# A change to a kernel

A Trainium2 kernel in raw Bass. Each change is traced through the code before it is run; then its result is given, and at the end why.

## The inputs

From the reference program:

~~~python
kernel_name = 'mk_hybrid_d1_jaxref_r8_3f8856'
~~~

The reference program's inputs, by name, type and shape:

~~~text
L0_attn_a_x: float32 [2, 1024, 128]
L0_attn_a_norm_w: float32 [128]
L0_attn_a_in_proj_w: float32 [512, 128]
L0_attn_a_conv_w: float32 [256, 1, 4]
L0_attn_a_conv_b: float32 [256]
L0_attn_a_x_proj_w: float32 [40, 256]
L0_attn_a_dt_proj_w: float32 [256, 8]
L0_attn_a_dt_proj_b: float32 [256]
L0_attn_a_A_log: float32 [256, 16]
L0_attn_a_D: float32 [256]
L0_attn_a_out_proj_w: float32 [128, 256]
L0_attn_b_norm_w: float32 [128]
L0_attn_b_in_proj_w: float32 [772, 128]
L0_attn_b_conv_w: float32 [512, 4]
L0_attn_b_conv_b: float32 [512]
L0_attn_b_dt_bias: float32 [4]
L0_attn_b_A_log: float32 [4]
L0_attn_b_D: float32 [4]
L0_attn_b_ssm_norm_w: float32 [256]
L0_attn_b_out_proj_w: float32 [128, 256]
L0_attn_b_post_norm_w: float32 [128]
L0_attn_b_gate_w: float32 [384, 128]
L0_attn_b_up_w: float32 [384, 128]
L0_attn_b_down_w: float32 [128, 384]
L0_ffn_gate_weight: float32 [8, 128]
L0_ffn_shared_gate_up: float32 [1876, 128]
L0_ffn_shared_down: float32 [128, 938]
L0_ffn_experts_gate_up: float32 [8, 1876, 128]
L0_ffn_experts_down: float32 [8, 128, 938]
~~~

## The kernel

This version passes the check below. Parts that the changes do not touch are left out, as marked.

~~~python
import itertools
from contextlib import ExitStack
import numpy as np
import concourse.bass as bass
from concourse import mybir
F32 = mybir.dt.float32
F32R = mybir.dt.float32r
I32 = mybir.dt.int32
ALU = mybir.AluOpType
ACT = mybir.ActivationFunctionType
AX = mybir.AxisListType
P = 128
BATCH, SEQ = 2, 1024
T = BATCH * SEQ
CH = 512
NCH = T // CH
DI = 256
FT = DI // P
TAPS = 4
NST = 16
RANK = 8
PADC = 4
PADDED = SEQ + PADC
EXPERTS = 8
INTER = 938
# ... lines 26 to 29 left out
GW = 2 * INTER
TOP = 2
TT = T // P
TILES = NI + 1
RING = 3
GATHERS = 8
SLOT_TILES = (TOP * T + EXPERTS * (P - 1)) // P
HALVES = (INTER // 2 + 1, INTER // 2 - 1)
# ... lines 38 to 40 left out
VA_NORM, VA_CB, VA_DTB, VA_D, VA_ALOG = 0, 1, 3, 5, 7
VB_NORM, VB_POST, VB_SSM, VB_CB, VB_D = 39, 40, 41, 43, 47
VA_TAPS, VB_TAPS = 49, 57
NV = 73
class Core:
    def __init__(self, nc, ctx):
        self.nc, self.ctx = nc, ctx
    def sb(self, name, shape, dt=F32, ctx=None):
        return (ctx or self.ctx).enter_context(self.nc.sbuf_tensor(name, shape, dt))
# ... lines 50 to 52 left out
        return self.sb(name, shape, F32, ctx=ctx), rounded
    def sem(self, name, ctx=None):
        return (ctx or self.ctx).enter_context(self.nc.semaphore(name))
def cols(c):
    return slice(c * CH, (c + 1) * CH)
def load_stage(k, d):
    nc = k.nc
    k.x = k.sb("x", [P, T])
    k.xn = k.sb("xn", [P, T])
    k.vec = k.sb("vec", [P, NV])
    k.ones = k.sb("ones", [P, P])
    k.eye = k.sb("eye", [P, P])
    k.half = k.sb("half", [P, P])
    k.eps = k.sb("eps", [P, 4])
    k.ps = k.ctx.enter_context(nc.psum_tensor("ps", [P, 8, CH], F32))
# ... lines 68 to 86 left out
    with nc.Block() as block:
        @block.sync
        def _(sp):
            for c in range(NCH):
                sp.dma_start(k.x[:, cols(c)], d["xT"][:, cols(c)]).then_inc(k.x_loaded[c], 16)
            sp.dma_start(k.vec[:, :], d["vec"]).then_inc(k.vec_loaded, 16)
            sp.dma_start(k.eye[:, :], d["eye"]).then_inc(k.eye_loaded, 16)
            sp.dma_start(k.fc[:, :], d["fc"].partition_broadcast(P)).then_inc(k.eye_loaded, 16)
            sp.dma_start(k.places[:, :], d["places"]).then_inc(k.eye_loaded, 16)
            sp.dma_start(k.masks[:, :, :], d["masks"]).then_inc(k.eye_loaded, 16)
            sp.dma_start(k.w_gate[:, :], d["w_gateF"]).then_inc(k.eye_loaded, 16)
        @block.gpsimd
        def _(pool):
            nc.gpsimd.memset(k.one[:, :], 1.0)
            nc.gpsimd.memset(k.raw_gu[:, 1, 2 * NI * P + TAIL:2 * NI * P + UT], 0.0)\
                .then_inc(k.gap_zero, 1)
        @block.vector
        def _(dve):
            nc.vector.memset(k.ones[:, :], 1.0 / P)
            nc.vector.memset(k.half[:, :], 1.0 / DI)
            for i, eps in enumerate((1e-5, 1e-5 * 1e-5 / (1.0 + 1e-5), 1e-5 * 1e-6 / (1.0 + 1e-6), 1e-6)):
                last = nc.vector.memset(k.eps[:, i:i + 1], eps)
            last.then_inc(k.eps_set, 1)
# ... lines 110 to 136 left out
class Norm:
    def __init__(self, k, tag, sem, sq_at, joint_at, plain_at, place, small, loaded=None):
# ... lines 139 to 141 left out
        self.centred, self.squared, self.var_ready, self.joint_log, self.plain_log, self.joint_ready, self.plain_ready, \
            self.kept, self.scaled, self.normed = [sem(f"{tag}_{n}") for n in (
# ... lines 144 to 159 left out
    def of_scalar(self, act):
# ... lines 161 to 168 left out
        for c in range(NCH):
# ... lines 170 to 172 left out
            nc.scalar.activation(self.plain_at(c), k.ps[:, self.VAR + c, :], ACT.Ln, bias=k.eps[:, 0:1])\
                .then_inc(self.plain_log, 1)
        for c in range(NCH):
            act.wait_ge(self.joint_log, c + 1)
            nc.scalar.activation(self.joint_at(c), self.joint_at(c), ACT.Exp, scale=-0.5).then_inc(self.joint_ready, 1)
        for c in range(NCH):
            act.wait_ge(self.plain_log, c + 1)
            nc.scalar.activation(self.plain_at(c), self.plain_at(c), ACT.Exp, scale=-0.5).then_inc(self.plain_ready, 1)
    def keep_centred(self, dve):
        k, nc = self.k, self.nc
        for c in range(NCH):
            dve.wait_ge(self.squared, c + 1)
            nc.vector.tensor_copy(k.xn[:, cols(c)], k.ps[:, self.CENT + c, :]).then_inc(self.kept, 1)
    def scale(self, dve):
        k, nc = self.k, self.nc
        for c in range(NCH):
            dve.wait_ge(self.joint_ready, c + 1)
            nc.vector.tensor_tensor(self.place(c), k.ps[:, self.CENT + c, :], self.joint_at(c), ALU.mult)\
                .then_inc(self.scaled, 1)
    def of_pool(self, pool):
        k, nc = self.k, self.nc
        for c in range(NCH):
            pool.wait_ge(self.kept, c + 1)
            pool.wait_ge(self.plain_ready, c + 1)
# ... lines 197 to 238 stand in the diff
            sp.dma_start(w_dt[32:40, :], d["w_dtA"]).then_inc(w_loaded, 16)
# ... lines 240 to 333 stand in the diff
            dve.wait_ge(taps_loaded, 16)
            dve.wait_ge(w_loaded, 16 * 4)
            dve.wait_ge(k.vec_loaded, 16)
# ... lines 337 to 551 stand in the diff
    stage, counters = ExitStack(), ExitStack()
    sb = lambda name, shape, dt=F32: k.sb(f"{tag}_{name}", shape, dt, ctx=stage)
    spent = []
    def sems(names):
        made = [k.sem(f"{tag}_{n}", counters) for n in names.split()]
        spent.extend(made)
        return made
    raw_ring, ring = k.twin(tag + "_ring", [P, RING, EW], stage)
    x_hi, x_lo = [sb(n, [P, T], F32R) for n in ("x_hi", "x_lo")]
# ... lines 561 to 563 left out
    rows, lane_rows = k.twin(tag + "_rows", [P, SLOT_TILES, P], stage)
# ... lines 565 to 584 left out
    PAIRS, SLOTS = TOP * TT, SLOT_TILES + 1
# ... lines 586 to 589 left out
    both = rows[:, 0:PAIRS, :].rearrange("p (a t) m -> p a t m", a=TOP)
    x_loaded = k.gathered
    def gathered(j):
        before = len(range(j % GATHERS, SLOT_TILES, GATHERS))
        return 16 * (j // GATHERS + 1 + which * before)
    w_loaded = sems(" ".join(f"w_loaded{b}" for b in range(RING)))
# ... lines 596 to 610 left out
    G, R, XT = 0, 6, 5
    UPS = (2, 3, 7)
    SUMS = (4, 5, 4, 4)
    LAST = (5, 6, 0, 1)
    XB, TR, Y2 = 4, 5, 7
    NQ = NCH * TILES
    L = EXPERTS
    N = TT * EXPERTS
    FOUND = 3 * N
    at = L + TT
# ... lines 621 to 643 left out
    with stage, nc.Block() as block:
        @block.sync
        def _(sp):
# ... lines 647 to 665 left out
            for n in range(RING + 1, EXPERTS + 1):
                at = 2 * SLOT_TILES + n - RING
                first = sp.value_load(table[0:1, at:at + 1], min_val=1, max_val=SLOT_TILES)
# ... lines 669 to 683 left out
        def _(pool):
            def split_expert(n):
                place = (n - 1) % RING
                high, low, dn = ring[:, place, 0:GW], ring[:, place, GW:2 * GW], down_of(ring, place)
                raw, raw_dn = raw_ring[:, place, GW:2 * GW], down_of(raw_ring, place)
# ... lines 689 to 724 left out
        def _(pe):
# ... lines 726 to 734 left out
            def logits_of(c):
                pe.wait_ge(normed, c + 1)
                for t in range(4 * c, 4 * c + 4):
                    last = nc.tensor.matmul(ps[:, R, t * EXPERTS:(t + 1) * EXPERTS], k.xn[:, t * P:(t + 1) * P],
                                            k.w_gate[:, :], start=True, stop=True)
                last.then_inc(logits_ready, 1)
            def turn_tokens(c):
                if c:
                    pe.wait_ge(tokens_copied, c)
                for t in range(4):
                    last = nc.tensor.transpose(ps[:, XT, t * P:(t + 1) * P],
# ... lines 746 to 1191 left out
            def add(c):
                done = (c + 1) * TILES
                dve.wait_ge(summed, done if done <= NPRE else done + SLOT_TILES)
                nc.vector.tensor_tensor(k.x[:, cols(c)], k.x[:, cols(c)], ps[:, SUMS[c], :], ALU.add)\
                    .then_inc(x_added, 1)
# ... lines 1197 to 1265 left out
def mixer_b_stage(k, d, spent):
    nc, ps = k.nc, k.ps
    stage = ExitStack()
    sb = lambda name, shape, dt=F32: k.sb("b_" + name, shape, dt, ctx=stage)
    sem = lambda name: k.sem("b_" + name)
    HEADS, HD = 4, 64
# ... lines 1272 to 1274 left out
    DTW = 2 * DI + 2 * P
# ... lines 1276 to 1278 left out
    sz, x_split = k.twin("b_sz", [P, FT, T], stage)
    y = sb("y", [P, FT, T])
    xp = sb("xp", [P, T])
    raw_b = sb("raw_b", [P, T])
    shifted = sb("shifted", [P, 2, SEQ])
    w_in = sb("w_in", [P, DTW + HEADS])
    w_out = sb("w_out", [P, FT, P])
# ... lines 1286 to 1288 left out
    neg_a = sb("neg_a", [P, HEADS])
# ... lines 1290 to 1294 left out
    x_dt, x_end, state = [sb(n, [P, 2, HEADS, HD]) for n in ("x_dt", "x_end", "state")]
# ... lines 1296 to 1300 left out
    gate = sb("gate", [P, 2, CH])
# ... lines 1302 to 1304 left out
        x_end_ready, y_summed, ds_ready, kept_ready, state_ready, yd_ready, yz_ready, squared, ms_ready, ms_saved = \
# ... lines 1306 to 1313 left out
        low_ready, tile_summed, x_added = [sem("m_" + n) for n in (
            "out_ready log_done rms_ready out_scaled res_done x_folded n_squared n_ready n_log n_done scaled_in high_x "
            "low_x mlp_loaded mlp_weighed mlp_high mlp_ready g_ready u_ready gate_done prod_done high_ready "
            "low_ready tile_summed x_added").split()]
    norm = Norm(k, "nb", sem, sq_at=lambda c: bc[:, 1, cols(c)], joint_at=lambda c: y[:, 0, cols(c)],
                plain_at=lambda c: y[:, 1, cols(c)], place=lambda c: xp[:, cols(c)], small=k.eps[:, 2:3])
    CHANNELS = (3, 0, 1)
    RAW_BANK = (0, 2, 6)
    ROT = 4
    Y, S, M, D, F, E, TR = 0, 2, 3, 4, 5, 6, 7
    OUT, N, G, O = 4, 0, 4, 0
# ... lines 1325 to 1342 left out
    with stage, nc.Block() as block:
        @block.sync
        def _(sp):
            sp.dma_start(w_in[:, :], d["w_inB"]).then_inc(loaded, 16)
            sp.dma_start(head_rows[:, :, :].rearrange("p a b -> p (a b)"), d["headsB"].partition_broadcast(P))\
                .then_inc(loaded, 16)
            sp.dma_start(w_out[:, :, :], d["w_outB"]).then_inc(loaded, 16)
            sp.dma_start(w_raw[:, 0:2 * MT * P], d["w_guB"]).then_inc(mlp_loaded, 16)
            sp.dma_start(w_raw[:, 2 * MT * P:], d["w_dnB"]).then_inc(mlp_loaded, 16)
            for used in spent:
                sp.sem_clear(used)
# ... lines 1354 to 1566 left out
            def save(g):
                act.wait_ge(ms_ready, g + 1)
                nc.scalar.activation(rms[:, g, :], ps[:, M, :], ACT.Copy).then_inc(ms_saved, 1)
# ... lines 1570 to 1659 left out
        def _(pool):
            def convolve(b):
                at = slice(b * SEQ, (b + 1) * SEQ)
# ... lines 1663 to 1711 left out
        def _(dve):
            def convolve(i, b):
                j, at = CHANNELS[i], slice(b * SEQ, (b + 1) * SEQ)
                out, raw = conv_of(j)[:, at], raw_at(i)
                before = (b * len(CHANNELS) + i) * TAPS
                dve.wait_ge(raw_ready[i], 2 * b + 2)
                nc.vector.tensor_scalar(out, raw, tap(j, 0), None, ALU.mult).then_inc(conv_step, 1)
                for s in range(1, TAPS):
                    dve.wait_ge(conv_step, before + s)
                    nc.vector.scalar_tensor_tensor(out=out[:, s:], in0=raw[:, 0:SEQ - s], scalar=tap(j, s),
                                                   in1=out[:, s:], op0=ALU.mult, op1=ALU.add).then_inc(conv_step, 1)
            def dt_bias():
                dve.wait_ge(dt_ready, 1)
                nc.vector.tensor_tensor(dt[:, :, :], ps[:, ROT + NCH % 2, 0:TT * HEADS].rearrange("p (t h) -> p t h", h=HEADS),
                                        head_rows[:, 0, :].unsqueeze(1).to_broadcast([P, TT, HEADS]), ALU.add)\
                    .then_inc(dt_step, 1)
# ... lines 1728 to 1827 left out
            for c in range(NCH):
                dve.wait_ge(out_ready, c + 1)
# ... lines 1830 to 1832 left out
                nc.vector.tensor_tensor(k.xn[:, cols(c)], k.xn[:, cols(c)], ps[:, OUT + c, :], ALU.add).then_inc(res_done, 1)
            def scale_in(c):
                dve.wait_ge(n_done, c + 1)
                nc.vector.tensor_tensor(xp[:, cols(c)], k.xn[:, cols(c)], raw_b[:, cols(c)], ALU.mult).then_inc(scaled_in, 1)
# ... lines 1837 to 1842 left out
            for q in range(NQ):
                dve.wait_ge(gate_done, q + 1)
                dve.wait_ge(u_ready, q + 1)
# ... lines 1846 to 1855 left out
def build(nc, d, out):
    ctx = ExitStack()
    with ctx:
# ... lines 1859 to 1865 left out
        g_counters, _ = ffn_stage(k, d, 1, "g", [], out)
        g_counters.close()
def layout(i):
    a = lambda n: np.asarray(i[n])
    col = lambda v: a(v).reshape(-1, P).T
    vec = [col("L0_attn_a_norm_w"), col("L0_attn_a_conv_b"), col("L0_attn_a_dt_proj_b"), col("L0_attn_a_D"),
           a("L0_attn_a_A_log").reshape(FT, P, NST).transpose(1, 0, 2).reshape(P, FT * NST),
           col("L0_attn_b_norm_w"), col("L0_attn_b_post_norm_w"), col("L0_attn_b_ssm_norm_w"),
           col("L0_attn_b_conv_b"), np.repeat(a("L0_attn_b_D"), 64).reshape(FT, P).T,
           a("L0_attn_a_conv_w").reshape(FT, P, TAPS).transpose(1, 0, 2).reshape(P, FT * TAPS),
           a("L0_attn_b_conv_w").reshape(4, P, TAPS).transpose(1, 0, 2).reshape(P, 4 * TAPS)]
    xw = a("L0_attn_a_x_proj_w")
    order = np.concatenate([xw[RANK:], xw[:RANK]])
    m = {
# ... lines 1880 to 1886 stand in the diff
        "w_outA": a("L0_attn_a_out_proj_w").T.reshape(FT, P, P).transpose(1, 0, 2),
    }
    w = a("L0_attn_b_in_proj_w")
    m["w_inB"] = w.T
    m["headsB"] = np.concatenate([a("L0_attn_b_dt_bias"), a("L0_attn_b_A_log")])
    m["w_outB"] = a("L0_attn_b_out_proj_w").T.reshape(FT, P, P).transpose(1, 0, 2)
    m["masks"] = np.stack([np.triu(np.ones((P, P), np.float32)), np.tril(np.ones((P, P), np.float32), -1)], axis=1)
    m["w_guB"] = np.concatenate([a("L0_attn_b_gate_w"), a("L0_attn_b_up_w")]).T
    m["w_dnB"] = a("L0_attn_b_down_w").T.reshape(3, P, P).transpose(1, 0, 2).reshape(P, 3 * P)
# ... lines 1896 to 1925 left out
~~~

## The check

Each version is built for the chip and then run in the instruction-level simulator with its race detector on. The run must end, and the outputs must be finite and agree with the reference within bounds. A version can fail by a data race, a semaphore race, a deadlock, NaN or inf, wrong values, a read of memory that it has not written, or a refusal by the build. The simulator fills memory that was never written with NaN and refuses most reads of bytes that still belong to an earlier tile.

## Change 1, to the kernel above

~~~diff
--- before.py
+++ after.py
@@ -197,42 +197,57 @@
             nc.gpsimd.tensor_tensor(k.xn[:, cols(c)], k.xn[:, cols(c)], self.plain_at(c), ALU.mult)\
                 .then_inc(self.normed, 1)
 def mixer_a_stage(k, d):
-    nc = k.nc
+    nc, ps = k.nc, k.ps
     stage = ExitStack()
     sb = lambda name, shape, dt=F32: k.sb("a_" + name, shape, dt, ctx=stage)
     counters, spent = ExitStack(), []
     def sem(name):
         spent.append(k.sem("a_" + name, counters))
         return spent[-1]
+    STEPS = NST * FT
+    DEPTH = 4
     w_in = sb("w_in", [P, 2 * DI])
-    w_tap = sb("w_tap", [P, TAPS, P])
-    taps = sb("taps", [P, TAPS, P])
-    raw = sb("raw", [P, BATCH, PADDED])
+    w_tap = sb("w_tap", [P, FT, TAPS, P])
+    taps = sb("taps", [P, FT, TAPS, P])
     w_x = sb("w_x", [P, FT, 40])
     w_dt = sb("w_dt", [40, DI])
     w_out = sb("w_out", [P, FT, P])
+    skip = sb("skip", [P, FT, P])
     xp = sb("xp", [P, BATCH, PADDED])
     neg_a = sb("neg_a", [P, FT, NST])
     u, sz, delta, du = [sb(n, [P, FT, T]) for n in ("u", "sz", "delta", "du")]
     sel = sb("sel", [64, 32, P], F32R)
     rows = sb("rows", [64, T], F32R)
-    sel_set, folded = sem("sel_set"), sem("folded")
     dt_row = sb("dt_row", [40, T])
-    ps = k.ps
-    w_loaded, taps_loaded, pad_zero, taps_ready, xz_ready, bank_read, conv_step, u_ready, bc_ready, high_done, \
-        rows_done, dt_ready, \
-        pre_ready, abs_done, exp_done, log_done, delta_ready, du_ready, a_ready = [sem(n) for n in (
-            "w_loaded taps_loaded pad_zero taps_ready xz_ready bank_read conv_step u_ready bc_ready high_done "
-            "rows_done dt_ready "
-            "pre_ready abs_done exp_done log_done delta_ready du_ready a_ready").split()]
+    decayed_in = sb("b_u", [P, DEPTH, CH])
+    h = sb("h", [P, DEPTH, CH])
+    hc = sb("hc", [P, DEPTH, CH])
+    c_sb = sb("c_sb", [P, 2, CH])
+    state = sb("state", [P, STEPS])
+    yz = sb("yz", [P, FT, CH])
+    Y, B, O, C, A = 0, 2, 3, 4, 5
+    NA = 3
+    w_loaded, taps_loaded, pad_zero, folded, taps_ready, skip_ready, sel_set, a_ready, first_ready, first_read, o_ready, \
+        o_read, u_ready, rows_high, dt_kept, rows_done, rest_done, exp_done, log_done, delta_ready, du_ready, \
+        z_ready, b_ready, c_ready, c_copied, decay_ready, bu_ready, scanned, saved, hc_ready, y_added, yz_ready, \
+        x_folded = [sem(n) for n in (
+            "w_loaded taps_loaded pad_zero folded taps_ready skip_ready sel_set a_ready first_ready first_read o_ready "
+            "o_read u_ready rows_high dt_kept rows_done rest_done exp_done log_done delta_ready du_ready "
+            "z_ready b_ready c_ready c_copied decay_ready bu_ready scanned saved hc_ready y_added yz_ready "
+            "x_folded").split()]
     norm = Norm(k, "na", sem, sq_at=lambda c: delta[:, 0, cols(c)], joint_at=lambda c: du[:, 0, cols(c)],
                 plain_at=lambda c: du[:, 1, cols(c)],
                 place=lambda c: xp[:, c // 2, PADC + (c % 2) * CH:PADC + (c % 2 + 1) * CH], small=k.eps[:, 1:2],
                 loaded=k.x_loaded)
-    with nc.Block() as block:
+    TAPS0, TAPS1, PROJECT, XPROJ, DT0, DT1, Z0, Z1 = range(8)
+    USES = [[TAPS0, TAPS1, XPROJ, DT0, DT1, Z0, Z1], [TAPS0, TAPS1, PROJECT, XPROJ, DT0, DT1, Z0, Z1],
+            [TAPS0, TAPS1, PROJECT, XPROJ, DT0, DT1, Z0, Z1], [PROJECT], [PROJECT]]
+    def use(g, what):
+        return sum(len(v) for v in USES[:g]) + USES[g].index(what)
+    with stage, nc.Block() as block:
         @block.sync
         def _(sp):
-            sp.dma_start(taps[:, :, :].rearrange("p a b -> p (a b)"), d["tapsA"].partition_broadcast(P))\
+            sp.dma_start(taps[:, :, :, :].rearrange("p f a b -> p (f a b)"), d["tapsA"].partition_broadcast(P))\
                 .then_inc(taps_loaded, 16)
             sp.dma_start(w_in[:, :], d["w_inA"]).then_inc(w_loaded, 16)
             sp.dma_start(w_x[:, :, :], d["w_xA"]).then_inc(w_loaded, 16)
@@ -240,94 +255,282 @@
             sp.dma_start(w_out[:, :, :], d["w_outA"]).then_inc(w_loaded, 16)
             load_shared(k, d, sp)
             sp.dma_start(k.xn_rows[0:1, :], d["eye"][0:1, :]).then_inc(k.first_row, 16)
-        @block.gpsimd
-        def _(pool):
-            nc.gpsimd.memset(xp[:, :, 0:PADC], 0.0).then_inc(pad_zero, 1)
-            nc.gpsimd.memset(raw[:, :, 0:PADC], 0.0).then_inc(pad_zero, 1)
-            norm.of_pool(pool)
         @block.tensor
         def _(pe):
-            def in_proj(c):
+            def convolution(c, f, bank):
                 b, t0 = divmod(c * CH, SEQ)
-                pe.wait_ge(norm.scaled, c + 1)
-                for j in range(2 * FT):
-                    n = c * 2 * FT + j
-                    if n >= 4:
-                        pe.wait_ge(bank_read, n - 3)
-                    if j == 1:
-                        for tap in range(TAPS):
-                            off = PADC + t0 - (TAPS - 1) + tap
-                            last = nc.tensor.matmul(ps[:, n % 4, :], w_tap[:, tap, :],
-                                                    xp[:, b, off:off + CH], start=(tap == 0), stop=(tap == TAPS - 1))
-                    else:
-                        last = nc.tensor.matmul(ps[:, n % 4, :], w_in[:, j * P:(j + 1) * P],
-                                                xp[:, b, PADC + t0:PADC + t0 + CH], start=True, stop=True)
-                    last.then_inc(xz_ready, 1)
-            def x_proj(c):
-                pe.wait_ge(bank_read, c * 2 * FT + 2)
-                pe.wait_ge(u_ready, c + 1)
-                if c >= 1:
-                    pe.wait_ge(rows_done, c)
+                for tap in range(TAPS):
+                    off = PADC + t0 - (TAPS - 1) + tap
+                    last = nc.tensor.matmul(ps[:, bank, :], w_tap[:, f, tap, :], xp[:, b, off:off + CH],
+                                            start=(tap == 0), stop=(tap == TAPS - 1))
+                return last
+            def z_of(c, f, bank):
+                b, t0 = divmod(c * CH, SEQ)
+                return nc.tensor.matmul(ps[:, bank, :], w_in[:, DI + f * P:DI + (f + 1) * P],
+                                        xp[:, b, PADC + t0:PADC + t0 + CH], start=True, stop=True)
+            def u_done(c):
+                if c:
+                    pe.wait_ge(u_ready, c)
+                else:
+                    pe.wait_ge(first_read, FT)
+            def x_proj(c, bank):
+                u_done(c)
                 for f in range(FT):
-                    last = nc.tensor.matmul(ps[0:40, 4, :], w_x[:, f, :], u[:, f, cols(c)],
+                    last = nc.tensor.matmul(ps[0:40, bank, :], w_x[:, f, :], u[:, f, cols(c)],
                                             start=(f == 0), stop=(f == FT - 1))
-                last.then_inc(bc_ready, 1)
-            def dt_proj(c):
-                pe.wait_ge(rows_done, c + 1)
+                return last
+            def dt_proj(c, f, bank):
+                pe.wait_ge(dt_kept, c + 1)
+                return nc.tensor.matmul(ps[:, bank, :], w_dt[32:40, f * P:(f + 1) * P], dt_row[32:40, cols(c)],
+                                        start=True, stop=True)
+            def project(g, bank):
+                pe.wait_ge(yz_ready, (g + 1) * FT)
                 for f in range(FT):
-                    n = c * FT + f
-                    if n >= 2:
-                        pe.wait_ge(pre_ready, n - 1)
-                    nc.tensor.matmul(ps[:, 5 + n % 2, :], w_dt[32:40, f * P:(f + 1) * P],
-                                     dt_row[32:40, cols(c)], start=True, stop=True).then_inc(dt_ready, 1)
+                    last = nc.tensor.matmul(ps[:, bank, :], w_out[:, f, :], yz[:, f, :], start=(f == 0), stop=(f == FT - 1))
+                return last
+            def in_turn(g, what):
+                n = use(g, what)
+                if n:
+                    pe.wait_ge(o_read, n)
+                if what in (TAPS0, TAPS1):
+                    last = convolution(g + 1, what - TAPS0, O)
+                elif what == PROJECT:
+                    last = project(g - 1, O)
+                elif what == XPROJ:
+                    last = x_proj(g + 1, O)
+                elif what in (DT0, DT1):
+                    last = dt_proj(g + 1, what - DT0, O)
+                else:
+                    last = z_of(g + 1, what - Z0, O)
+                last.then_inc(o_ready, 1)
+            def half_sequence(g):
+                at = cols(g)
+                def broadcast(n):
+                    m = g * NST + n
+                    if m:
+                        pe.wait_ge(bu_ready, m)
+                    nc.tensor.matmul(ps[:, B, :], sel[:, n, :], rows[:, at], start=True, stop=True).then_inc(b_ready, 1)
+                    if m:
+                        pe.wait_ge(c_copied, m)
+                    nc.tensor.matmul(ps[:, C, :], sel[:, NST + n, :], rows[:, at], start=True, stop=True)\
+                        .then_inc(c_ready, 1)
+                def accumulate(n):
+                    for f in range(FT):
+                        s = n * FT + f
+                        if n == 0:
+                            if g:
+                                pe.wait_ge(yz_ready, (g - 1) * FT + f + 1)
+                            u_done(g)
+                            nc.tensor.matmul(ps[:, Y + f, :], skip[:, f, :], u[:, f, at], start=True, stop=False)
+                        pe.wait_ge(hc_ready, g * STEPS + s + 1)
+                        nc.tensor.matmul(ps[:, Y + f, :], k.eye[:, :], hc[:, s % DEPTH, :],
+                                         start=False, stop=(n == NST - 1)).then_inc(y_added, 1)
+                if g:
+                    pe.wait_ge(o_read, use(g - 1, XPROJ) + 1)
+                broadcast(0)
+                if g + 1 < NCH:
+                    in_turn(g, TAPS0)
+                broadcast(1)
+                for n in range(2, NST):
+                    broadcast(n)
+                    accumulate(n - 2)
+                    if g + 1 < NCH:
+                        if n == 2:
+                            in_turn(g, TAPS1)
+                        if n == 6:
+                            in_turn(g, XPROJ)
+                        if n in (8, 9):
+                            in_turn(g, DT0 + n - 8)
+                        if n in (12, 13):
+                            in_turn(g, Z0 + n - 12)
+                    if g and n == 4:
+                        in_turn(g, PROJECT)
+                accumulate(NST - 2)
+                accumulate(NST - 1)
             norm.of_tensor(pe)
             pe.wait_ge(w_loaded, 16 * 4)
             pe.wait_ge(folded, 1)
-            pe.wait_ge(taps_ready, TAPS)
-            pe.wait_ge(pad_zero, 2)
-            in_proj(0)
-            for c in range(NCH):
-                if c + 1 < NCH:
-                    in_proj(c + 1)
-                x_proj(c)
-                dt_proj(c)
+            pe.wait_ge(taps_ready, FT * TAPS)
+            pe.wait_ge(pad_zero, 1)
+            pe.wait_ge(norm.scaled, 1)
+            pe.wait_ge(norm.plain_log, NCH)
+            for f in range(FT):
+                convolution(0, f, f).then_inc(first_ready, 1)
+            x_proj(0, 2).then_inc(first_ready, 1)
+            dt_proj(0, 0, 3).then_inc(first_ready, 1)
+            dt_proj(0, 1, 0).then_inc(first_ready, 1)
+            z_of(0, 0, 1).then_inc(first_ready, 1)
+            pe.wait_ge(rows_done, 1)
+            z_of(0, 1, 2).then_inc(first_ready, 1)
+            pe.wait_ge(norm.scaled, NCH)
+            pe.wait_ge(skip_ready, FT)
+            pe.wait_ge(sel_set, 2)
+            pe.wait_ge(first_read, 3 * FT)
+            for g in range(NCH):
+                half_sequence(g)
+            in_turn(NCH, PROJECT)
         @block.scalar
         def _(act):
+            def both(v, c):
+                return v[:, :, cols(c)]
+            def conv_bias(f):
+                return k.vec[:, VA_CB + f:VA_CB + f + 1]
+            def dt_bias(f):
+                return k.vec[:, VA_DTB + f:VA_DTB + f + 1]
+            def keep_rows(c, bank):
+                nc.scalar.activation(dt_row[32:40, cols(c)], ps[32:40, bank, :], ACT.Copy).then_inc(dt_kept, 1)
+                nc.scalar.activation(rows[0:32, cols(c)], ps[0:32, bank, :], ACT.Copy).then_inc(rows_high, 1)
+            def parts(c, f, bank):
+                nc.scalar.activation(du[:, f, cols(c)], ps[:, bank, :], ACT.Abs, bias=dt_bias(f)).then_inc(rest_done, 1)
+                return nc.scalar.activation(delta[:, f, cols(c)], ps[:, bank, :], ACT.Relu, bias=dt_bias(f))
+            def softplus_exp(c):
+                act.wait_ge(rest_done, (c + 1) * FT)
+                nc.scalar.activation(both(du, c), both(du, c), ACT.Exp, scale=-1.0).then_inc(exp_done, 1)
+            def softplus_log(c):
+                act.wait_ge(exp_done, c + 1)
+                nc.scalar.activation(both(du, c), both(du, c), ACT.Ln, bias=1.0).then_inc(log_done, 1)
+            def turn(g, what):
+                act.wait_ge(o_ready, use(g, what) + 1)
+            def between(g, s):
+                c = g + 1
+                if c < NCH:
+                    if s in (3, 7):
+                        f = s // 4
+                        turn(g, TAPS0 + f)
+                        nc.scalar.activation(u[:, f, cols(c)], ps[:, O, :], ACT.Identity, bias=conv_bias(f))\
+                            .then_inc(o_read, 1)
+                if s == 9:
+                    if c < NCH:
+                        act.wait_ge(o_read, use(g, TAPS1) + 1)
+                        nc.scalar.activation(both(u, c), both(u, c), ACT.Silu).then_inc(u_ready, 1)
+                    if g:
+                        act.wait_ge(o_read, use(g - 1, Z1) + 1)
+                    else:
+                        act.wait_ge(first_read, 3 * FT)
+                    nc.scalar.activation(both(sz, g), both(sz, g), ACT.Silu).then_inc(z_ready, 1)
+                    nc.scalar.preload_act_table_set("exp_and_others")
+                if c < NCH:
+                    if s == 14:
+                        turn(g, XPROJ)
+                        keep_rows(c, O)
+                    if s in (18, 20):
+                        f = (s - 18) // 2
+                        turn(g, DT0 + f)
+                        parts(c, f, O).then_inc(o_read, 1)
+                    if s == 21:
+                        softplus_exp(c)
+                    if s == 22:
+                        softplus_log(c)
+                        nc.scalar.preload_act_table_set("exp_and_others")
+                    if s in (26, 28):
+                        f = (s - 26) // 2
+                        turn(g, Z0 + f)
+                        nc.scalar.activation(sz[:, f, cols(c)], ps[:, O, :], ACT.Copy).then_inc(o_read, 1)
+            def half_sequence(g):
+                half = g % 2
+                def save(s):
+                    act.wait_ge(scanned, g * STEPS + s + 1)
+                    nc.scalar.activation(state[:, s:s + 1], h[:, s % DEPTH, CH - 1:CH], ACT.Copy).then_inc(saved, 1)
+                for s in range(STEPS):
+                    m = g * STEPS + s
+                    n, f = divmod(s, FT)
+                    if s == 0:
+                        act.wait_ge(delta_ready, g + 1)
+                    if m >= NA:
+                        act.wait_ge(scanned, m - NA + 1)
+                    nc.scalar.activation(ps[:, A + m % NA, :], delta[:, f, cols(g)], ACT.Exp, scale=neg_a[:, f, n:n + 1])\
+                        .then_inc(decay_ready, 1)
+                    if f == 0:
+                        act.wait_ge(c_ready, g * NST + n + 1)
+                        if g or n >= 2:
+                            act.wait_ge(hc_ready, m - 2)
+                        nc.scalar.activation(c_sb[:, n % 2, :], ps[:, C, :], ACT.Copy).then_inc(c_copied, 1)
+                    if half == 0 and s >= NA:
+                        save(s - NA)
+                    between(g, s)
+                if half == 0:
+                    for s in range(STEPS - NA, STEPS):
+                        save(s)
             norm.of_scalar(act)
             act.wait_ge(k.vec_loaded, 16)
-            act.wait_ge(pad_zero, 2)
-            for c in range(NCH):
-                b, t0 = divmod(c * CH, SEQ)
-                for j in range(2 * FT):
-                    n = c * 2 * FT + j
-                    act.wait_ge(xz_ready, n + 1)
-                    if j == 0:
-                        nc.scalar.activation(raw[:, b, PADC + t0:PADC + t0 + CH], ps[:, n % 4, :], ACT.Copy)\
-                            .then_inc(bank_read, 1)
-                    elif j < FT:
-                        nc.scalar.activation(u[:, j, cols(c)], ps[:, n % 4, :], ACT.Silu,
-                                             bias=k.vec[:, VA_CB + j:VA_CB + j + 1]).then_inc(bank_read, 1)
-                    else:
-                        nc.scalar.activation(sz[:, j - FT, cols(c)], ps[:, n % 4, :], ACT.Silu).then_inc(bank_read, 1)
-                act.wait_ge(conv_step, (c + 1) * TAPS)
-                nc.scalar.activation(u[:, 0, cols(c)], u[:, 0, cols(c)], ACT.Silu, bias=k.vec[:, VA_CB:VA_CB + 1])\
-                    .then_inc(u_ready, 1)
             nc.scalar.activation(neg_a[:, :, :], k.vec[:, VA_ALOG:VA_ALOG + FT * NST]
                                  .rearrange("p (f n) -> p f n", f=FT), ACT.Exp).then_inc(a_ready, 1)
+            for f in range(FT):
+                act.wait_ge(first_ready, f + 1)
+                last = nc.scalar.activation(u[:, f, cols(0)], ps[:, f, :], ACT.Silu, bias=conv_bias(f))
+                last.then_inc(first_read, 1)
+            nc.scalar.preload_act_table_set("exp_and_others")
+            act.wait_ge(first_read, FT)
+            act.wait_ge(first_ready, 3)
+            keep_rows(0, 2)
             act.wait_ge(norm.normed, NCH)
-            for b in range(BATCH):
-                at = slice(b * SEQ, (b + 1) * SEQ)
-                act.wait_ge(pre_ready, (b + 1) * 2 * FT)
-                for f in range(FT):
-                    nc.scalar.activation(du[:, f, at], delta[:, f, at], ACT.Abs).then_inc(abs_done, 1)
-                for f in range(FT):
-                    act.wait_ge(abs_done, b * FT + f + 1)
-                    nc.scalar.activation(du[:, f, at], du[:, f, at], ACT.Exp, scale=-1.0).then_inc(exp_done, 1)
-                for f in range(FT):
-                    act.wait_ge(exp_done, b * FT + f + 1)
-                    nc.scalar.activation(du[:, f, at], du[:, f, at], ACT.Ln, bias=1.0).then_inc(log_done, 1)
+            for f, bank in enumerate((3, 0)):
+                act.wait_ge(first_ready, 4 + f)
+                parts(0, f, bank).then_inc(first_read, 1)
+            softplus_exp(0)
+            softplus_log(0)
+            nc.scalar.preload_act_table_set("exp_and_others")
+            for f, bank in enumerate((1, 2)):
+                act.wait_ge(first_ready, 6 + f)
+                nc.scalar.activation(sz[:, f, cols(0)], ps[:, bank, :], ACT.Copy).then_inc(first_read, 1)
+            act.wait_ge(a_ready, 2)
+            act.wait_ge(norm.scaled, NCH)
+            for g in range(NCH):
+                half_sequence(g)
         @block.vector
         def _(dve):
+            def low_rows(c, bank):
+                dve.wait_ge(rows_high, c + 1)
+                dve.wait_ge(dt_kept, c + 1)
+                return nc.vector.tensor_tensor(rows[32:64, cols(c)], ps[0:32, bank, :],
+                                               rows[0:32, cols(c)].bitcast(F32), ALU.subtract)
+            def gate(g):
+                for f in range(FT):
+                    dve.wait_ge(y_added, (g + 1) * STEPS - FT + f + 1)
+                    dve.wait_ge(z_ready, g + 1)
+                    nc.vector.tensor_tensor(yz[:, f, :], ps[:, Y + f, :], sz[:, f, cols(g)], ALU.mult).then_inc(yz_ready, 1)
+            def add(g):
+                dve.wait_ge(o_ready, use(g + 1, PROJECT) + 1)
+                dve.wait_ge(x_folded, g + 1)
+                nc.vector.tensor_tensor(k.x[:, cols(g)], k.x[:, cols(g)], ps[:, O, :], ALU.add).then_inc(o_read, 1)
+            def half_sequence(g):
+                half, b = g % 2, g // 2
+                def times_b(n):
+                    dve.wait_ge(b_ready, g * NST + n + 1)
+                    if n == 0:
+                        dve.wait_ge(du_ready, g + 1)
+                    m = (g * NST + n) * FT
+                    if m >= DEPTH:
+                        dve.wait_ge(scanned, m - DEPTH + FT)
+                    p = n % 2 * FT
+                    nc.vector.tensor_tensor(decayed_in[:, p:p + FT, :], du[:, :, cols(g)],
+                                            ps[:, B, :].unsqueeze(1).to_broadcast([P, FT, CH]), ALU.mult)\
+                        .then_inc(bu_ready, 1)
+                def scan(s):
+                    m = g * STEPS + s
+                    dve.wait_ge(decay_ready, m + 1)
+                    dve.wait_ge(bu_ready, g * NST + s // FT + 1)
+                    if m >= DEPTH:
+                        dve.wait_ge(hc_ready, m - DEPTH + 1)
+                    if half == 0 and s >= DEPTH:
+                        dve.wait_ge(saved, b * STEPS + s - DEPTH + 1)
+                    if half == 1:
+                        dve.wait_ge(saved, b * STEPS + (STEPS if s < DEPTH else s + 1))
+                    initial = state[:, s:s + 1] if half else 0.0
+                    nc.vector.tensor_tensor_scan(h[:, s % DEPTH, :], ps[:, A + m % NA, :], decayed_in[:, s % DEPTH, :],
+                                                 initial, ALU.mult, ALU.add).then_inc(scanned, 1)
+                times_b(0)
+                for n in range(NST):
+                    scan(FT * n)
+                    if n + 1 < NST:
+                        times_b(n + 1)
+                    scan(FT * n + 1)
+                    if g and n == 1:
+                        gate(g - 1)
+                    if g and n == 5:
+                        add(g - 1)
+                    if g + 1 < NCH and n == 8:
+                        low_rows(g + 1, O).then_inc(o_read, 1)
             dve.wait_ge(k.eye_loaded, 80)
             nc.vector.tensor_tensor(k.cent[:, :], k.eye[:, :], k.ones[:, :], ALU.subtract).then_inc(k.cent_set, 1)
             norm.keep_centred(dve)
@@ -337,215 +540,68 @@
             nc.vector.tensor_scalar(w_in[:, :], w_in[:, :], k.vec[:, VA_NORM:VA_NORM + 1], (1.0 + 1e-5) ** -0.5,
                                     ALU.mult, ALU.mult).then_inc(folded, 1)
             dve.wait_ge(folded, 1)
-            for tap in range(TAPS):
-                nc.vector.tensor_tensor(w_tap[:, tap, :], w_in[:, P:DI], taps[:, tap, :], ALU.mult)\
-                    .then_inc(taps_ready, 1)
+            for f in range(FT):
+                nc.vector.tensor_tensor(w_tap[:, f, :, :], taps[:, f, :, :],
+                                        w_in[:, f * P:(f + 1) * P].unsqueeze(1).to_broadcast([P, TAPS, P]), ALU.mult)\
+                    .then_inc(taps_ready, TAPS)
             norm.scale(dve)
-            dve.wait_ge(pad_zero, 2)
-            def convolve(c):
-                b, t0 = divmod(c * CH, SEQ)
-                for tap in range(TAPS):
-                    off = PADC + t0 - (TAPS - 1) + tap
-                    src, to, w = raw[:, b, off:off + CH], u[:, 0, cols(c)], k.vec[:, VA_TAPS + tap:VA_TAPS + tap + 1]
-                    if tap == 0:
-                        dve.wait_ge(bank_read, c * 2 * FT + 1)
-                        nc.vector.tensor_scalar(to, src, w, None, ALU.mult).then_inc(conv_step, 1)
-                    else:
-                        dve.wait_ge(conv_step, c * TAPS + tap)
-                        nc.vector.scalar_tensor_tensor(out=to, in0=src, scalar=w, in1=to, op0=ALU.mult,
-                                                       op1=ALU.add).then_inc(conv_step, 1)
-            convolve(0)
-            for c in range(NCH):
-                if c + 1 < NCH:
-                    convolve(c + 1)
-                dve.wait_ge(bc_ready, c + 1)
-                nc.vector.tensor_copy(rows[0:32, cols(c)], ps[0:32, 4, :]).then_inc(high_done, 1)
-                nc.vector.tensor_copy(dt_row[32:40, cols(c)], ps[32:40, 4, :])
-                dve.wait_ge(high_done, c + 1)
-                nc.vector.tensor_tensor(rows[32:64, cols(c)], ps[0:32, 4, :],
-                                        rows[0:32, cols(c)].bitcast(F32), ALU.subtract).then_inc(rows_done, 1)
-                for f in range(FT):
-                    n = c * FT + f
-                    dve.wait_ge(dt_ready, n + 1)
-                    nc.vector.tensor_scalar(delta[:, f, cols(c)], ps[:, 5 + n % 2, :],
-                                            k.vec[:, VA_DTB + f:VA_DTB + f + 1], None, ALU.add).then_inc(pre_ready, 1)
-            dve.wait_ge(a_ready, 1)
-            nc.vector.tensor_scalar(neg_a[:, :, :], neg_a[:, :, :], -1.0, None, ALU.mult).then_inc(a_ready, 1)
+            for f in range(FT):
+                nc.vector.tensor_scalar(skip[:, f, :], k.eye[:, :], k.vec[:, VA_D + f:VA_D + f + 1], None, ALU.mult)\
+                    .then_inc(skip_ready, 1)
             for half in range(2):
                 src = k.eye[32 * half:32 * half + 32, 32 * half:32 * half + 32]
                 nc.vector.tensor_copy(sel[32 * half:32 * half + 32, :, :],
                                       src.unsqueeze(2).to_broadcast([32, 32, P])).then_inc(sel_set, 1)
-            for b in range(BATCH):
-                at = slice(b * SEQ, (b + 1) * SEQ)
-                for f in range(FT):
-                    n = b * FT + f + 1
-                    dve.wait_ge(log_done, n)
-                    nc.vector.scalar_tensor_tensor(out=delta[:, f, at], in0=delta[:, f, at], scalar=0.0,
-                                                   in1=du[:, f, at], op0=ALU.max, op1=ALU.add).then_inc(delta_ready, 1)
-                    dve.wait_ge(delta_ready, n)
-                    nc.vector.tensor_tensor(du[:, f, at], delta[:, f, at], u[:, f, at], ALU.mult).then_inc(du_ready, 1)
-    HALVES = SEQ // CH
-    STEPS = NST * FT
-    DEPTH = 4
-    decayed_in = sb("b_u", [P, DEPTH, CH])
-    h = sb("h", [P, DEPTH, CH])
-    hc = sb("hc", [P, DEPTH, CH])
-    c_sb = sb("c_sb", [P, 2, CH])
-    state = sb("state", [P, STEPS])
-    yz = sb("yz", [P, FT, CH])
-    yd = sb("yd", [P, FT, CH])
-    Y, B, C, A, O = 0, 2, 4, 5, 7
-    b_ready, c_ready, c_copied, decay_ready, bu_ready, scanned, saved, hc_ready, y_added, y_ready, yd_ready, \
-        yz_ready, out_ready, res_ready, x_added = [sem(n) for n in (
-            "b_ready c_ready c_copied decay_ready bu_ready scanned saved hc_ready y_added y_ready yd_ready "
-            "yz_ready out_ready res_ready x_added").split()]
-    def at_half(b, half):
-        return bass.ds(b * SEQ + half * CH, CH)
-    with stage, nc.Block() as block:
-        @block.tensor
-        def _(pe):
-            def half_sequence(b, half):
-                first = half == 0 and b == 0
-                g = b * HALVES + half
-                def broadcast(n):
-                    m = g * NST + n
-                    if not (first and n < 2):
-                        pe.wait_ge(bu_ready, (m - 1) * FT)
-                    nc.tensor.matmul(ps[:, B + n % 2, :], sel[:, n, :], rows[:, at_half(b, half)],
-                                     start=True, stop=True).then_inc(b_ready, 1)
-                    if not (first and n < 1):
-                        pe.wait_ge(c_copied, m)
-                    nc.tensor.matmul(ps[:, C, :], sel[:, NST + n, :], rows[:, at_half(b, half)],
-                                     start=True, stop=True).then_inc(c_ready, 1)
-                def accumulate(n):
-                    for f in range(FT):
-                        s = n * FT + f
-                        pe.wait_ge(hc_ready, g * STEPS + s + 1)
-                        if n == 0 and not first:
-                            pe.wait_ge(yd_ready, (g - 1) * FT + f + 1)
-                        nc.tensor.matmul(ps[:, Y + f, :], k.eye[:, :], hc[:, s % DEPTH, :],
-                                         start=(n == 0), stop=(n == NST - 1)).then_inc(y_added, 1)
-                broadcast(0)
-                broadcast(1)
-                for n in range(2, NST):
-                    broadcast(n)
-                    accumulate(n - 2)
-                    if n == 4 and not first:
-                        project(g - 1)
-                accumulate(NST - 2)
-                accumulate(NST - 1)
-            def project(g):
-                if g:
-                    pe.wait_ge(res_ready, g)
-                for f in range(FT):
-                    pe.wait_ge(yz_ready, g * FT + f + 1)
-                    last = nc.tensor.matmul(ps[:, O, :], w_out[:, f, :], yz[:, f, :], start=(f == 0), stop=(f == FT - 1))
-                last.then_inc(out_ready, 1)
-            for b in range(BATCH):
-                for half in range(HALVES):
-                    half_sequence(b, half)
-            project(BATCH * HALVES - 1)
-        @block.scalar
-        def _(act):
-            def half_sequence(b, half):
-                first = half == 0 and b == 0
-                g = b * HALVES + half
-                for n in range(NST):
-                    for f in range(FT):
-                        s = n * FT + f
-                        if not (first and s < 2):
-                            act.wait_ge(scanned, g * STEPS + s - 1)
-                        nc.scalar.activation(ps[:, A + s % 2, :], delta[:, f, at_half(b, half)], ACT.Exp,
-                                             scale=neg_a[:, f, n:n + 1]).then_inc(decay_ready, 1)
-                        if f == 0:
-                            act.wait_ge(c_ready, g * NST + n + 1)
-                            if not (first and n < 2):
-                                act.wait_ge(hc_ready, g * STEPS + s - 2)
-                            nc.scalar.activation(c_sb[:, n % 2, :], ps[:, C, :], ACT.Copy).then_inc(c_copied, 1)
-                        if half + 1 < HALVES and s >= 1:
-                            act.wait_ge(scanned, g * STEPS + s)
-                            nc.scalar.activation(state[:, s - 1:s], h[:, (s - 1) % DEPTH, CH - 1:CH], ACT.Copy)\
-                                .then_inc(saved, 1)
-                if half + 1 < HALVES:
-                    act.wait_ge(scanned, (g + 1) * STEPS)
-                    nc.scalar.activation(state[:, STEPS - 1:STEPS], h[:, (STEPS - 1) % DEPTH, CH - 1:CH], ACT.Copy)\
-                        .then_inc(saved, 1)
-            for b in range(BATCH):
-                for half in range(HALVES):
-                    half_sequence(b, half)
-        @block.vector
-        def _(dve):
-            def half_sequence(b, half):
-                first = half == 0 and b == 0
-                g = b * HALVES + half
-                def times_b(s):
-                    n, f = divmod(s, FT)
-                    if f == 0:
-                        dve.wait_ge(b_ready, g * NST + n + 1)
-                    if not (first and s < DEPTH):
-                        dve.wait_ge(scanned, g * STEPS + s - DEPTH + 1)
-                    nc.vector.tensor_tensor(decayed_in[:, s % DEPTH, :], du[:, f, at_half(b, half)], ps[:, B + n % 2, :],
-                                            ALU.mult).then_inc(bu_ready, 1)
-                times_b(0)
-                for s in range(STEPS):
-                    if s + 1 < STEPS:
-                        times_b(s + 1)
-                    dve.wait_ge(decay_ready, g * STEPS + s + 1)
-                    dve.wait_ge(bu_ready, g * STEPS + s + 1)
-                    if not (first and s < DEPTH):
-                        dve.wait_ge(hc_ready, g * STEPS + s - DEPTH + 1)
-                    if half == 0 and s >= DEPTH:
-                        dve.wait_ge(saved, b * STEPS + s - DEPTH + 1)
-                    if half == 1:
-                        dve.wait_ge(saved, b * STEPS + (STEPS if s < DEPTH else s + 1))
-                    initial = state[:, s:s + 1] if half else 0.0
-                    nc.vector.tensor_tensor_scan(h[:, s % DEPTH, :], ps[:, A + s % 2, :], decayed_in[:, s % DEPTH, :],
-                                                 initial, ALU.mult, ALU.add).then_inc(scanned, 1)
-                    if s == 2 and not first:
-                        gate(g - 1)
-                    if s == 10 and not first:
-                        add(g - 1)
-            def gate(g):
-                at = slice(g * CH, (g + 1) * CH)
-                dve.wait_ge(y_added, (g + 1) * STEPS)
-                for f in range(FT):
-                    nc.vector.scalar_tensor_tensor(out=yd[:, f, :], in0=u[:, f, at],
-                                                   scalar=k.vec[:, VA_D + f:VA_D + f + 1], in1=ps[:, Y + f, :],
-                                                   op0=ALU.mult, op1=ALU.add).then_inc(yd_ready, 1)
-                for f in range(FT):
-                    dve.wait_ge(yd_ready, g * FT + f + 1)
-                    nc.vector.tensor_tensor(yz[:, f, :], yd[:, f, :], sz[:, f, at], ALU.mult).then_inc(yz_ready, 1)
-            def add(g):
-                at = slice(g * CH, (g + 1) * CH)
-                dve.wait_ge(out_ready, g + 1)
-                nc.vector.tensor_tensor(yd[:, 0, :], ps[:, O, :], k.xn[:, at], ALU.add).then_inc(res_ready, 1)
-                dve.wait_ge(res_ready, g + 1)
-                nc.vector.tensor_tensor(k.x[:, at], k.x[:, at], yd[:, 0, :], ALU.add).then_inc(x_added, 1)
-            for b in range(BATCH):
-                for half in range(HALVES):
-                    half_sequence(b, half)
-            gate(BATCH * HALVES - 1)
-            add(BATCH * HALVES - 1)
+            dve.wait_ge(a_ready, 1)
+            nc.vector.tensor_scalar(neg_a[:, :, :], neg_a[:, :, :], -1.0, None, ALU.mult).then_inc(a_ready, 1)
+            low_rows(0, 2).then_inc(rows_done, 1)
+            dve.wait_ge(log_done, 1)
+            dve.wait_ge(first_read, 2 * FT)
+            nc.vector.tensor_tensor(delta[:, :, cols(0)], delta[:, :, cols(0)], du[:, :, cols(0)], ALU.add)\
+                .then_inc(delta_ready, 1)
+            dve.wait_ge(delta_ready, 1)
+            nc.vector.tensor_tensor(du[:, :, cols(0)], delta[:, :, cols(0)], u[:, :, cols(0)], ALU.mult)\
+                .then_inc(du_ready, 1)
+            for g in range(NCH):
+                half_sequence(g)
+            gate(NCH - 1)
+            add(NCH - 1)
         @block.gpsimd
         def _(pool):
+            def both(v, c):
+                return v[:, :, cols(c)]
+            nc.gpsimd.memset(xp[:, :, 0:PADC], 0.0).then_inc(pad_zero, 1)
+            norm.of_pool(pool)
             shared = split_shared(k, pool)
-            def half_sequence(b, half):
-                first = half == 0 and b == 0
-                g = b * HALVES + half
+            def half_sequence(g):
                 for s in range(STEPS):
                     n, f = divmod(s, FT)
-                    pool.wait_ge(scanned, g * STEPS + s + 1)
+                    m = g * STEPS + s
+                    pool.wait_ge(scanned, m + 1)
                     if f == 0:
                         pool.wait_ge(c_copied, g * NST + n + 1)
-                    if not (first and s < DEPTH):
-                        pool.wait_ge(y_added, g * STEPS + s - DEPTH + 1)
+                    if m >= DEPTH:
+                        pool.wait_ge(y_added, m - DEPTH + 1)
                     nc.gpsimd.tensor_tensor(hc[:, s % DEPTH, :], h[:, s % DEPTH, :], c_sb[:, n % 2, :], ALU.mult)\
                         .then_inc(hc_ready, 1)
-                    if s % 4 == 3:
+                    if g + 1 < NCH:
+                        if s == 23:
+                            pool.wait_ge(log_done, g + 2)
+                            pool.wait_ge(o_read, use(g, DT1) + 1)
+                            nc.gpsimd.tensor_tensor(both(delta, g + 1), both(delta, g + 1), both(du, g + 1), ALU.add)\
+                                .then_inc(delta_ready, 1)
+                        if s == 25:
+                            pool.wait_ge(delta_ready, g + 2)
+                            nc.gpsimd.tensor_tensor(both(du, g + 1), both(delta, g + 1), both(u, g + 1), ALU.mult)\
+                                .then_inc(du_ready, 1)
+                    if s == 21:
+                        pool.wait_ge(norm.normed, g + 1)
+                        nc.gpsimd.tensor_tensor(k.x[:, cols(g)], k.x[:, cols(g)], k.xn[:, cols(g)], ALU.add)\
+                            .then_inc(x_folded, 1)
+                    if s % 4 == 1 and s < 20:
                         next(shared, None)
-            for b in range(BATCH):
-                for half in range(HALVES):
-                    half_sequence(b, half)
+            for g in range(NCH):
+                half_sequence(g)
     return counters, spent
 def ffn_stage(k, d, which, tag, cleared, out=None):
     nc, ps = k.nc, k.ps
@@ -1880,7 +1936,7 @@
         "xT": a("L0_attn_a_x").reshape(T, P).T,
         "vec": np.concatenate(vec, axis=1),
         "eye": np.eye(P, dtype=np.float32),
-        "tapsA": a("L0_attn_a_conv_w")[P:, 0, :].T.reshape(TAPS * P),
+        "tapsA": a("L0_attn_a_conv_w")[:, 0, :].reshape(FT, P, TAPS).transpose(0, 2, 1).reshape(FT * TAPS * P),
         "w_inA": a("L0_attn_a_in_proj_w").T,
         "w_xA": order.T.reshape(FT, P, 40).transpose(1, 0, 2),
         "w_dtA": a("L0_attn_a_dt_proj_w").T,
~~~

### Trace

1. Hunks in order.
- Hunk 1: `taps` and `w_tap` become [P, FT, TAPS, P]; `raw` and `yd` go; `skip` is added; the scan buffers move up; banks are Y 0-1, B 2, O 3, C 4, A 5-7 (`NA = 3`); new semaphores; `USES` and `use` number the turns on bank O; the two blocks merge into one.
- Hunk 2: PE does both convolutions, a prologue on banks 0-3, then `half_sequence` with `in_turn`; ACT gets `parts`, `keep_rows`, `between`, `preload_act_table_set`; DVE gets `low_rows`, `gate`, `add`, a two-slot `times_b`.
- Hunk 3: the DVE prologue builds `w_tap`, `skip`, `sel`; the second block goes, and its barrier with it; Pool forms `delta` and `du` for chunk g+1, folds `k.xn` into `k.x`, and calls `next(shared)` on a new schedule.
- Hunk 4: `tapsA` holds both feature tiles.

2. Turns on bank O. `use` gives g=0: 0-6; g=1: 7-14 (PROJECT 9, XPROJ 10); g=2: 15-22 (PROJECT 17); g=3: 23; final: 24. Each turn waits `o_read >= n` and has one reader increment: ACT for TAPS, DT and Z, `add` for PROJECT, `low_rows` for XPROJ. `low_rows` waits `rows_high` and `dt_kept`, so both ACT reads of O finish before the DVE read. Every increment follows `o_ready >= n+1`, which follows `o_read >= n`, so the two engines' increments form one chain. The total is 25.

3. Can the interleaving stall? For g=1: PE TAPS0 follows `broadcast(0)` and is read at ACT s=3; TAPS1 (n=2) at s=7. PROJECT at n=4 waits `o_read >= 9` (s=7) and `yz_ready >= 2` (DVE n=1). ACT s=8 waits `c_ready` of `broadcast(4)`, issued before PROJECT. XPROJ at PE n=6 waits `o_read >= 10` from `add` at DVE n=5, after `scan(11)`, which needs `bu_ready` of n=5, the s=11 decay and `hc_ready` for s=7; all come from `broadcast(5)` or earlier. DT0 at PE n=8 waits `low_rows` at DVE n=8, after `times_b(9)`, which waits `b_ready >= g*16+10`.

4. That wait needs `broadcast(9)`. PE order at n=8 is `broadcast(8)`, `accumulate(6)`, `in_turn(g, DT0)`; `broadcast(9)` comes only after it. For g=0, `use(0, DT0) = 3`, so PE stands at `pe.wait_ge(o_read, 3)`. The increments to 1 and 2 come from ACT s=3 and s=7. The third comes from `low_rows(1, O).then_inc(o_read, 1)`.

5. DVE order at n=8: `scan(16)`, then `times_b(9)` since `n + 1 < NST`, then `scan(17)`, then `if g + 1 < NCH and n == 8: low_rows`. `times_b(9)` opens with `dve.wait_ge(b_ready, g * NST + n + 1)`, that is `b_ready >= 10`. `b_ready` rises once per `broadcast`; after `broadcast(0..8)` it is 9. The tenth is `broadcast(9)`, behind the PE wait of step 4. Can another engine lift `o_read` to 3? ACT's next increment is at s=18, `parts(c, 0, O).then_inc(o_read, 1)`, behind `turn(0, DT0)`, `o_ready >= 4`, which the blocked DT0 matmul gives. `add` does not run for g=0. So PE waits on DVE and DVE waits on PE: a cycle on every schedule, at g=0, with PE at n=8.

6. What can fail before that point? Prologue bank 0: `dt_proj(0, 1, 0)` overwrites the f=0 convolution; `x_proj` waited `first_read >= FT` earlier on PE, which covers banks 0 and 1. Bank 2: `z_of(0, 1, 2)` follows `rows_done >= 1`. Bank 3: `dt_proj(0, 0, 3)` follows `dt_kept >= 1`. In `parts` the Abs read precedes the Relu that increments `first_read`; the Trainium skill, PSUM page, states that ScalarE's queue is strict FIFO, and the Abs is also awaited by `softplus_exp`. Banks B (2), O (3) and Y (0, 1) are first rewritten after `first_read >= 6`.

7. Norm banks. `CENT` and `VAR` are set in lines left out. PE waits `norm.plain_log >= NCH` and `norm.scaled >= 1` before banks 0-3, and `norm.scaled >= NCH` before bank 4; ACT waits `norm.scaled >= NCH` before banks 5-7. This fits `VAR` at 0 and `CENT` at 4, and `keep_centred` precedes `norm.scale` on DVE. The printed lines show no gap here.

8. `du` and `delta` alias norm scratch. `parts(0, ...)` writes `du[:, 0, cols(0)]` and `du[:, 1, cols(0)]` after `norm.normed >= NCH`. `du[:, 0, cols(0)]` is `joint_at(0)`, read by `norm.scale`; ACT has passed `first_ready`, which follows `scaled >= 1`. `delta[:, 0]` is `sq_at`, consumed before `plain_log`. The DVE add waits `log_done >= 1` and `first_read >= 4`, both Relu writes. Ordered.

9. `first_read` counts: 2 Silu, 2 Relu, 2 copies, total 6. The last two wait `first_ready >= 6, 7`; the seventh needs `rows_done`, from `low_rows(0, 2)`, which waits only on `keep_rows(0, 2)`, earlier on ACT. The prologue ends.

10. Scan rings for n < 8. `times_b(1)` writes slots 2-3 at m=2 with no wait on `scanned`. `times_b(2)`, m=4, waits `scanned >= 2`, the readers of slots 0-1. Bank B is rewritten after `bu_ready >= m`. Bank `A + m % 3` waits `scanned >= m-2`. `save(s-3)` waits its own scan; `scan(s)` waits `saved >= s-3`, the save of s-4. `c_sb` at s=4 waits `hc_ready >= 2`. `accumulate(0)` starts each Y bank with the `skip` matmul and `start=True`; `skip_ready` and `sel_set` were awaited. ACT s=9 waits `o_read >= 2` before the Silu on `u`, and XPROJ waits `u_ready >= 1`.

11. Pool. `xp` pad is set and PE waits `pad_zero >= 1`, now the only increment. `split_shared` is left out; it gets 5 calls per chunk (s = 1, 5, 9, 13, 17), 20 in all against 32 before. Whether 20 suffice cannot be read, and a shortfall would show later than step 5.

12. Build. SBUF per partition: `taps` and `w_tap` +4 KiB, `skip` +1 KiB, `raw` -8224 B, `yd` -4 KiB; a net fall. `then_inc(taps_ready, TAPS)` twice gives 8, matching `FT * TAPS`; the Trainium skill does not say whether a compute increment of 4 or `preload_act_table_set` is accepted. Each DVE instruction has one PSUM input at most, and Pool touches none.

13. Ranking. The cycle of steps 4-5 is certain: PE at `o_read >= 3`, DVE at `b_ready >= 10` with `b_ready` at 9. No race was found ahead of it, and a refusal by the build rests only on unknown builder behaviour. The run is expected to deadlock in the first chunk.

Verdict before the run: it deadlocks (chance of passing: 2 in 100).

### Result

The version deadlocked.

~~~text
DeadlockException: Deadlock detected!
simulate(): machine quiescent with 5 timeline(s) still parked — deadlock:
  Core 0: PE waits for ACT, ACT waits for PE.
  Core 0: PE is stuck at I-228 (EventSemaphore, just before kernel.py:284): a_o_read (Sem133) is 2 and must be >= 3. ACT I-949 (Activation, kernel.py:385) would add 1, but comes 4 instructions after I-943, where ACT is stuck; 22 more instructions would add to it.
  Core 0: ACT is stuck at I-943 (EventSemaphore, just before kernel.py:447): a_c_ready (Sem145) is 9 and must be >= 10. PE I-233 (Matmult, kernel.py:315) would add 1, but comes 3 instructions after I-228, where PE is stuck; 54 more instructions would add to it.
  Core 0: SP is stuck at I-2912 (EventSemaphore, just before kernel.py:706): barrier_Pool_Activation_PE_DVE_SP_release (Sem97) is 0 and must be >= 1. PL I-2915 (EventSemaphore, just before kernel.py:746) would add 4, but comes 243 instructions after I-2485, where PL is stuck; 3 more instructions would add to it.
  Core 0: PL is stuck at I-2485 (EventSemaphore, just before kernel.py:585): a_scanned (Sem149) is 17 and must be >= 18. DVE I-1649 (TensorScalarPtr, kernel.py:520) would add 1, but comes 4 instructions after I-1643, where DVE is stuck; 110 more instructions would add to it.
  Core 0: DVE is stuck at I-1643 (EventSemaphore, just before kernel.py:506): a_b_ready (Sem144) is 9 and must be >= 10. PE I-231 (Matmult, kernel.py:312) would add 1, but comes 2 instructions after I-228, where PE is stuck; 54 more instructions would add to it.
~~~

## Trying a fix

Steps 4 and 5 found this fault: PE's `a_o_read` 2 of 3 is the DT0 wait, DVE's `a_b_ready` 9 of 10 is `times_b(9)`. ACT's `a_c_ready` 9 of 10 is the same missing `broadcast(9)`. `low_rows` must precede `times_b(9)`.

~~~diff
--- before.py
+++ after.py
@@ -530,5 +530,5 @@
                     if g and n == 5:
                         add(g - 1)
-                    if g + 1 < NCH and n == 8:
+                    if g + 1 < NCH and n == 7:
                         low_rows(g + 1, O).then_inc(o_read, 1)
             dve.wait_ge(k.eye_loaded, 80)
~~~

At n=7 `low_rows` follows `times_b(8)` and `scan(15)`, which need only `broadcast(8)` and earlier. XPROJ at PE n=6 and `keep_rows` at ACT s=14 come before it, so `o_read` reaches 3 while PE stands at DT0. Counts and the order on bank O stay. Later turns were followed through Z1 and PROJECT without a cycle. The main remaining risks are the 20 calls to `next(shared, None)` and values or races that the deadlock hid. Chance of passing: 77 in 100.

The patched version passed the check.

The run confirms that `low_rows` at `n == 7` ends the wait cycle and that no other fault fails the check; the patched version was not run on a chip. It cures the fault and keeps the change. Its wait for `keep_rows` adds no new order ahead of `scan(16)`, whose decay ACT issues at s=16, after `keep_rows` at s=14. "`low_rows` must precede `times_b(9)`" is too strong: by the code, DT0 and DT1 at PE `n in (9, 10)` would also do (not run).

## Why change 1 failed

The rule comes from the code: each engine meets its waits in program order, so the increment that a wait needs must not stand behind work that the waiting engine issues later. Before the change, `dt_proj` had its own banks in a block that ended before the scans began, so no broadcast stood behind its waits.

A chip would hang too: the Trainium skill, "Debugging Trainium Hangs", lists unsatisfiable semaphore waits as a cause of hangs.

The trace in hindsight. Steps 4 and 5 decided it: the run printed both waits as they gave them. One clause is false: step 12 finds no statement on a compute increment of 4, but the key constraints of the skill it cites give compute semaphores an increment of 1. Step 5 did not locate ACT's actual stop, `c_ready >= 10` at s=18. Step 3 omitted `times_b(6)` ahead of `add`; it needs `broadcast(6)`, which precedes XPROJ, so the finding holds. Step 7 guessed `CENT` and `VAR`; steps 8 and 11 rested on left-out lines. The run settles step 12: the build accepted `preload_act_table_set` and `then_inc(taps_ready, TAPS)`. The patched version keeps the 20 `next(shared, None)` calls that step 11 left open, and it passed, so they suffice for the check.

To carry over. When side work is placed at fixed loop indices on several engines, take each wait and list every wait that stands ahead of its releasing increment in the other engine's program. A look-ahead such as `times_b(n + 1)` must need nothing that the waiting engine issues after its own wait, if it stands ahead of the increment that releases that wait.
